# A change to a kernel

A Trainium2 kernel in raw Bass for eight cores. Each change is traced through the code before it is run; then its result is given, and at the end why.

## The inputs

From the reference program:

~~~python
kernel_name = 'mk_lm_tower_d1_tok_ids2048_r4_bf4629'
~~~

The reference program's inputs, by name, type and shape, before any split over the cores:

~~~text
x: int32 [16, 128]
L0_tok_E: float32 [32000, 128]
L0_tok_P: float32 [512, 128]
L0_attn_w_in: float32 [2560, 512]
L0_attn_w_out: float32 [512, 512]
L0_ffn_gate_W_packed: int32 [4096, 256]
L0_ffn_gate_scales: float32 [4096, 16]
L0_ffn_up_W_packed: int32 [4096, 256]
L0_ffn_up_scales: float32 [4096, 16]
L0_ffn_down_W_packed: int32 [512, 2048]
L0_ffn_down_scales: float32 [512, 128]
~~~

## The kernel

This version passes the check below.

~~~python
from contextlib import ExitStack
import concourse.bass as bass
from concourse import mybir
F32 = mybir.dt.float32
F16 = mybir.dt.float16
F8 = mybir.dt.float8e4
I32 = mybir.dt.int32
U32 = mybir.dt.uint32
U16 = mybir.dt.uint16
U8 = mybir.dt.uint8
ALU = mybir.AluOpType
ACT = mybir.ActivationFunctionType
AX_X = mybir.AxisListType.X
P = 128
CORES = 8
SEQS, SEQ_LEN = 16, 128
VOCAB, D_EMBED, D = 32000, 128, 512
MLP = 4096
HEAD_DIM, CHUNK = 32, 64
TT = SEQS // CORES
TOK = TT * SEQ_LEN
KT = D // P
CT = D // P
UNITS = 2
UC = CT // UNITS
UCP = UC * P
W = UC * TOK
Q, K, V, A, G = range(5)
RMS_EPS, LN_EPS = 1.1920928955078125e-07, 1e-05
A_LO, A_HI, PREFIX_LO = 0.6, 0.9995, 1e-06
GROUPS = 8
GW = MLP // GROUPS
MATS = 3
BLKS = 16
REP = P // BLKS
WORDS = 2 * GW
SLOTS = 4
PACKED_SLOTS = 3
STEPS = 2 * GROUPS
F_EXP, X_EXP, I_EXP = 12, 11, -11
CODE_UNIT = 64.0
PIECES = [(0, Q), (1, Q), (0, A), (0, K), (0, V), (1, A), (1, K), (1, V), (0, G), (1, G)]
PIECE_OF = {piece: i for i, piece in enumerate(PIECES)}
N_PIECES = len(PIECES)
WC_SLOTS = 5
FOLD_BANK, PIECE_BANK, PIECE_BANKS = 2, 4, 3
IOTA_BANK, PT_BANK, MEAN_BANK, EMB_BANK = 6, 5, 3, 4
RATE_BANK = SUM_BANK = WARM_BANK = 7
X2_BANK, GATE_BANK = 2, 4
WARM_FIRST, WARM_P = 6, 2
HEADS = P // HEAD_DIM
SUMS = UC * TT * HEADS
OUT_TILES = [(0, 0, D), (1, 0, D // 2), (1, D // 2, D // 2)]
FIRST_STEPS = 2
INTER_SLOTS, DOWN_LAG = 3, 2
def bank_of(i):
    return PIECE_BANK + i % PIECE_BANKS
class Steps:
    def __init__(self, eng, sem):
        self.eng, self.sem, self.n = eng, sem, 0
    def mark(self, instruction):
        instruction.then_inc(self.sem, 1)
        self.n += 1
        return self.n
    def wait(self, n):
        self.eng.wait_ge(self.sem, n)
    def run(self, instruction):
        self.wait(self.mark(instruction))
def lm_layer(nc, ids, table, p_rows, w_in, w_out, all_scales, packed, scale_parts, out):
    with ExitStack() as ctx:
        def sb(name, shape, dt):
            return ctx.enter_context(nc.sbuf_tensor(name, shape, dt))
        def sem(name):
            return ctx.enter_context(nc.semaphore(name))
        h = sb("h", [P, TT, D], F32)
        x2T = sb("x2T", [P, 2, KT, TOK], F16)
        xn2 = sb("xn2", [P, TT, 2, 2, P], F32)
        packed_sb = sb("packed_sb", [P, PACKED_SLOTS, MATS * WORDS], U8)
        codes = sb("codes", [P, 2, 2, MATS * WORDS], U8)
        sign = sb("sign", [P, MATS * WORDS], U8)
        scl = sb("scl", [P, 2, 2, MATS, GW], F16)
        wc = sb("wc", [P, WC_SLOTS, UCP], F32)
        w_out_sb = sb("w_out_sb", [P, CT, D], F32)
        w_elems = 2 * MATS * 2 * WORDS
        w0 = sb("w0", [P, w_elems], F16)
        w1 = sb("w1", [P, w_elems], F16)
        early = sb("early", [P, w_elems], F32)
        half = w_elems // 2
        slots = [t.rearrange("p (s m i w) -> p s m i w", s=2, m=MATS, i=2)
                 for t in (w0[:, :], w1[:, :], early[:, 0:half].bitcast(F16), early[:, half:].bitcast(F16))]
        at_p = N_PIECES * KT * UCP
        w_in_sb = early[:, 0:at_p].rearrange("p (j k c) -> p j k c", j=N_PIECES, k=KT)
        p_sb = early[:, at_p:at_p + D].rearrange("p (k e) -> p k e", k=KT)
        pc = early[:, at_p + D:at_p + 2 * D].rearrange("p (k e) -> p k e", k=KT)
        pt_sb = early[:, at_p + 2 * D:at_p + 3 * D]
        at_e = at_p + 3 * D
        emb = early[:, at_e:at_e + TT * P].rearrange("p (t e) -> p t e", t=TT)
        embs = early[:, at_e + TT * P:at_e + 2 * TT * P].rearrange("p (t e) -> p t e", t=TT)
        scales_sb = w1[:, 0:2 * MATS * GW].bitcast(F32).rearrange("p (m w) -> p m w", m=MATS)
        parts_sb = w1[:, 2 * MATS * GW:4 * MATS * GW].rearrange("p (s m w) -> p s m w", s=2, m=MATS)
        region = sb("region", [P, 8 * UNITS * W], F32)
        def unit_buffer(i):
            at = i * UNITS * W
            return region[:, at:at + UNITS * W].rearrange("p (u w) -> p u w", u=UNITS)
        tk, vs, sa, sg, qs, qr, mem, starts = (unit_buffer(i) for i in range(8))
        th = region[:, 0:2 * W].rearrange("p (b w) -> p b w", b=2)
        inter = region[:, 2 * W:(2 + INTER_SLOTS) * W].bitcast(F16)\
            .rearrange("p (b s w) -> p b s w", b=INTER_SLOTS, s=2)
        emb_t = sb("emb_t", [P, TOK], F32)
        embs_t = sb("embs_t", [P, TOK], F32)
        ident = sb("ident", [P, P], F32)
        iota = sb("iota", [P, P], F32)
        ones = sb("ones", [P, P], F32)
        mean = sb("mean", [P, P], F32)
        p_sum = sb("p_sum", [P, P], F32)
        head_mask = sb("head_mask", [P, HEADS], F32)
        rms = sb("rms", [P, UNITS, SUMS], F32)
        bias = sb("bias", [P, 4], F32)
        warm = sb("warm", [P, 4], F32)
        zeros = sb("zeros", [P, W], F16)
        ids_sb = sb("ids_sb", [P, TT], I32)
        ids_f = sb("ids_f", [P, 2, TT], F32)
        rows = sb("rows", [P, TT], I32)
        pmax = sb("pmax", [P, MATS], F32)
        gmax = sb("gmax", [P, MATS], F32)
        p2 = sb("p2", [P, MATS], F32)
        s_w = sb("s_w", [P, MATS], F32)
        s_up = sb("s_up", [P, MATS], F32)
        undo = sb("undo", [P, 4], F32)
        stats = sb("stats", [P, 2, TT, 6], F32)
        mv = sb("mv", [P, 2, TT, 2], F32)
        shift = sb("shift", [P, TT], F32)
        rstd = sb("rstd", [P, 2, TT], F32)
        ps = ctx.enter_context(nc.psum_tensor("ps", [P, 8, W], F32))
        ids_in, p_in, scales_in, w_out_in = sem("ids_in"), sem("p_in"), sem("scales_in"), sem("w_out_in")
        emb_in = [sem(f"emb_in{t}") for t in range(TT)]
        w_in_in = [sem(f"w_in_in{j}") for j in range(N_PIECES)]
        packed_in = [sem(f"packed_in{s}") for s in range(PACKED_SLOTS)]
        parts_stored, out_stored = sem("parts_stored"), sem("out_stored")
        scl_in = [sem(f"scl_in{s}") for s in range(2)]
        zeros_ready, ones_ready, iota_turned, ident_ready, mask_ready, rows_ready = (
            sem("zeros_ready"), sem("ones_ready"), sem("iota_turned"), sem("ident_ready"), sem("mask_ready"),
            sem("rows_ready"))
        p_summed, p_turned, pt_copied, mean_made, pc_ready = (
            sem("p_summed"), sem("p_turned"), sem("pt_copied"), sem("mean_made"), sem("pc_ready"))
        starts_zero, norm_ready, pool_zero, pmax_ready, gmax_ready, s_up_ready, scales_scaled, parts_ready, undo_ready = (
            sem("starts_zero"), sem("norm_ready"), sem("pool_zero"), sem("pmax_ready"), sem("gmax_ready"), sem("s_up_ready"), sem("scales_scaled"),
            sem("parts_ready"), sem("undo_ready"))
        emb_turned, emb_copied, h_made, var_ready, std_ready, embs_ready, embs_turned, embs_copied = (
            sem("emb_turned"), sem("emb_copied"), sem("h_made"), sem("var_ready"), sem("std_ready"),
            sem("embs_ready"), sem("embs_turned"), sem("embs_copied"))
        wc_made, wc_copied, piece_made = sem("wc_made"), sem("wc_copied"), sem("piece_made")
        q_squared, q_copied, sum_made, rms_ready, rms_inverted, rate_ready, rate_turned, q_normed = (
            sem("q_squared"), sem("q_copied"), sem("sum_made"), sem("rms_ready"), sem("rms_inverted"),
            sem("rate_ready"), sem("rate_turned"), sem("q_normed"))
        a_sig, k_tanh, v_copied, g_sig, y_ready = (
            sem("a_sig"), sem("k_tanh"), sem("v_copied"), sem("g_sig"), sem("y_ready"))
        attn_made, xn2_ready, x2_turned, x2_hi, x2_done, h_copied = (
            sem("attn_made"), sem("xn2_ready"), sem("x2_turned"), sem("x2_hi"), sem("x2_done"), sem("h_copied"))
        codes_ready, val_made, w_ready, step_used = (
            sem("codes_ready"), sem("val_made"), sem("w_ready"), sem("step_used"))
        gate_made, up_made, gelu_done, inter_ready, inter_hi, inter_done = (
            sem("gate_made"), sem("up_made"), sem("gelu_done"), sem("inter_ready"), sem("inter_hi"),
            sem("inter_done"))
        down_made, out_ready = sem("down_made"), sem("out_ready")
        dve_step = sem("dve_step")
        block = ctx.enter_context(nc.Block())
        def flat(ap):
            return ap.rearrange("p a b -> p (a b)")
        def turned(bank):
            return ps[:, bank, :].rearrange("p (k s) -> p k s", k=KT)
        def tile_tokens(t):
            return slice(t * SEQ_LEN, (t + 1) * SEQ_LEN)
        def unit_tokens(ap, t):
            return ap[:, t * UCP:(t + 1) * UCP]
        @block.sync
        def _(sp):
            def load_w_in(j):
                sp.dma_start(flat(w_in_sb[:, j]), w_in[j]).then_inc(w_in_in[j], 16)
            def load_packed(g):
                if g >= PACKED_SLOTS:
                    sp.wait_ge(codes_ready, g - PACKED_SLOTS + 1)
                sp.dma_start(packed_sb[:, g % PACKED_SLOTS, :], packed[g]).then_inc(packed_in[g % PACKED_SLOTS], 16)
            sp.dma_start(ids_sb[:, :], ids).then_inc(ids_in, 16)
            sp.dma_start(flat(p_sb), p_rows).then_inc(p_in, 16)
            load_w_in(0)
            sp.wait_ge(rows_ready, 1)
            load_w_in(1)
            sp.wait_ge(pool_zero, 1)
            sp.dma_start(flat(scales_sb), all_scales).then_inc(scales_in, 16)
            load_w_in(2)
            load_packed(0)
            load_w_in(3)
            load_packed(1)
            for j in range(4, N_PIECES):
                load_w_in(j)
            sp.dma_start(flat(w_out_sb), w_out).then_inc(w_out_in, 16)
            for g in range(2, GROUPS):
                load_packed(g)
            for i, (t, first, count) in enumerate(OUT_TILES):
                sp.wait_ge(out_ready, i + 1)
                sp.dma_start(out[t][:, first:first + count], h[:, t, first:first + count]).then_inc(out_stored, 16)
            sp.wait_ge(out_stored, 16 * len(OUT_TILES))
        @block.gpsimd
        def _(pool):
            def load_scales(g):
                src = scale_parts[g].unsqueeze(1).broadcast_to([BLKS, REP, 2 * MATS * GW])
                nc.gpsimd.dma_start(scl[:, g % 2].rearrange("p s m w -> p (s m w)"), src)\
                    .then_inc(scl_in[g % 2], 16)
            nc.gpsimd.memset(flat(starts), 0.0).then_inc(starts_zero, 1)
            pool.wait_ge(rows_ready, 1)
            for t in range(TT):
                nc.gpsimd.indirect_dma_start(
                    out=emb[:, t, :], out_offset=None, in_=table,
                    in_offset=bass.IndirectOffsetOnAxis(ap=rows[:, t:t + 1].bitcast(U32), axis=0),
                ).then_inc(emb_in[t], 16)
            nc.gpsimd.memset(gmax[:, :], 0.0).then_inc(pool_zero, 1)
            pool.wait_ge(pool_zero, 1)
            nc.gpsimd.partition_all_reduce(undo[:, 0:MATS], gmax[:, :], P,
                                           bass.bass_isa.ReduceOp.max).then_inc(pool_zero, 1)
            pool.wait_ge(pool_zero, 2)
            pool.wait_ge(pmax_ready, 1)
            nc.gpsimd.partition_all_reduce(gmax[:, :], pmax[:, :], P,
                                           bass.bass_isa.ReduceOp.max).then_inc(gmax_ready, 1)
            pool.wait_ge(parts_ready, 1)
            nc.gpsimd.dma_start(scale_parts.rearrange("g b w -> (g b) w"),
                                parts_sb.rearrange("p s m w -> p (s m w)")).then_inc(parts_stored, 16)
            pool.wait_ge(parts_stored, 16)
            load_scales(0)
            load_scales(1)
            for g in range(2, GROUPS):
                pool.wait_ge(w_ready, MATS * (g - 1))
                load_scales(g)
        @block.scalar
        def _(act):
            def convert(g, m):
                act.wait_ge(codes_ready, g + 1)
                if g == 1 and m == 0:
                    act.wait_ge(parts_stored, 16)
                if g == 2 and m == 0:
                    act.wait_ge(attn_made, TT)
                if g >= SLOTS and m == 0:
                    act.wait_ge(step_used, 2 * (g - SLOTS + 1))
                src = codes[:, g % 2].rearrange("p i (m w) -> p i m w", m=MATS)[:, :, m, :].bitcast(F8)
                nc.scalar.activation(slots[g % SLOTS][:, 1, m], src, ACT.Copy, scale=CODE_UNIT)\
                    .then_inc(val_made, 1)
            def piece(u, section):
                i = PIECE_OF[u, section]
                act.wait_ge(piece_made, i + 1)
                return ps[:, bank_of(i), :]
            def copy_emb(t):
                act.wait_ge(emb_turned, t + 1)
                nc.scalar.activation(emb_t[:, tile_tokens(t)], ps[:, EMB_BANK + t, 0:P], ACT.Copy)\
                    .then_inc(emb_copied, 1)
            def copy_embs(t):
                act.wait_ge(embs_turned, t + 1)
                nc.scalar.activation(embs_t[:, tile_tokens(t)], ps[:, EMB_BANK + t, 0:P], ACT.Copy)\
                    .then_inc(embs_copied, 1)
            def copy_wc(i):
                act.wait_ge(wc_made, i + 1)
                if i >= WC_SLOTS:
                    act.wait_ge(piece_made, i - WC_SLOTS + 1)
                nc.scalar.activation(wc[:, i % WC_SLOTS, :], ps[:, FOLD_BANK + i % 2, 0:UCP], ACT.Copy)\
                    .then_inc(wc_copied, 1)
            def first_std(t):
                act.wait_ge(var_ready, t + 1)
                nc.scalar.activation(rstd[:, 0, t:t + 1], mv[:, 0, t, 1:2], ACT.Sqrt, bias=bias[:, 1:2])\
                    .then_inc(std_ready, 1)
            def square(u):
                nc.scalar.activation(qr[:, u, :], piece(u, Q), ACT.Square).then_inc(q_squared, 1)
            def query(u):
                nc.scalar.activation(qs[:, u, :], piece(u, Q), ACT.Copy).then_inc(q_copied, 1)
            def rates(u):
                act.wait_ge(rms_inverted, 1)
                nc.scalar.activation(qr[:, u, :].rearrange("p (h e) -> p h e", e=HEAD_DIM),
                                     rms[:, u, :].unsqueeze(2).broadcast_to([P, SUMS, HEAD_DIM]), ACT.Copy)\
                    .then_inc(rate_ready, 1)
            def decay(u):
                nc.scalar.activation(sa[:, u, :], piece(u, A), ACT.Sigmoid, bias=bias[:, 0:1]).then_inc(a_sig, 1)
            def key(u):
                nc.scalar.activation(tk[:, u, :], piece(u, K), ACT.Tanh).then_inc(k_tanh, 1)
            def value(u):
                nc.scalar.activation(vs[:, u, :], piece(u, V), ACT.Copy).then_inc(v_copied, 1)
            def last_gate(t):
                act.wait_ge(piece_made, N_PIECES + t)
                src = ps[:, bank_of(N_PIECES - 1 + t), 0:UCP]
                nc.scalar.activation(unit_tokens(sg[:, 1, :], t), src, ACT.Sigmoid).then_inc(g_sig, 1)
            def second_std(t):
                act.wait_ge(var_ready, TT + t + 1)
                nc.scalar.activation(rstd[:, 1, t:t + 1], mv[:, 1, t, 1:2], ACT.Sqrt, bias=bias[:, 3:4],
                                     scale=2.0 ** (-2 * X_EXP)).then_inc(std_ready, 1)
            def second_norm(t):
                act.wait_ge(norm_ready, t + 1)
                for i in range(2):
                    src = ps[:, t, :].rearrange("p (b h r i) -> p i h b r", b=BLKS, h=2, i=2)[:, i]
                    dst = xn2[:, t, :, i, :].rearrange("p h (b r) -> p h b r", b=BLKS)
                    last = nc.scalar.activation(dst, src, ACT.Identity, bias=shift[:, t:t + 1],
                                                scale=rstd[:, 1, t:t + 1])
                last.then_inc(xn2_ready, 1)
            def x2_high(t):
                act.wait_ge(x2_turned, t + 1)
                nc.scalar.activation(x2T[:, 0, :, tile_tokens(t)], turned(X2_BANK + t), ACT.Copy).then_inc(x2_hi, 1)
            def copy_h(t):
                act.wait_ge(norm_ready, t + 1)
                nc.scalar.activation(h[:, t, :], ps[:, t, :], ACT.Copy).then_inc(h_copied, 1)
            def ffn_gelu(s):
                act.wait_ge(gate_made, s + 1)
                if s >= 2:
                    act.wait_ge(inter_done, s - 1)
                nc.scalar.activation(th[:, s % 2, :], ps[:, GATE_BANK + 2 * (s % 2), :], ACT.Gelu_apprx_tanh,
                                     scale=undo[:, 0:1]).then_inc(gelu_done, 1)
            def ffn_high(s):
                act.wait_ge(inter_ready, s + 1)
                if s >= INTER_SLOTS:
                    act.wait_ge(step_used, s - INTER_SLOTS + 1)
                nc.scalar.activation(inter[:, s % INTER_SLOTS, 0, :], th[:, s % 2, :], ACT.Copy).then_inc(inter_hi, 1)
            act.wait_ge(zeros_ready, 1)
            nc.scalar.activation(warm[:, 0:1], bias[:, 0:1], ACT.Sqrt)
            act.wait_ge(p_turned, 1)
            nc.scalar.activation(pt_sb, ps[:, PT_BANK, :], ACT.Copy).then_inc(pt_copied, 1)
            copy_wc(0)
            copy_emb(0)
            copy_emb(1)
            first_std(0)
            first_std(1)
            copy_wc(1)
            copy_embs(0)
            copy_embs(1)
            square(0)
            copy_wc(2)
            square(1)
            act.wait_ge(s_up_ready, 1)
            act.wait_ge(scales_in, 16)
            for m in range(MATS):
                nc.scalar.activation(parts_sb[:, 0, m, :], scales_sb[:, m, :], ACT.Copy, scale=s_up[:, m:m + 1])\
                    .then_inc(scales_scaled, 1)
            copy_wc(3)
            query(0)
            act.wait_ge(sum_made, UNITS)
            nc.scalar.activation(flat(rms[:, :, :]), ps[:, SUM_BANK, 0:UNITS * SUMS], ACT.Sqrt, bias=bias[:, 2:3],
                                 scale=1.0 / HEAD_DIM).then_inc(rms_ready, 1)
            query(1)
            copy_wc(4)
            nc.scalar.activation(warm[:, 1:2], bias[:, 0:1], ACT.Sigmoid)
            decay(0)
            rates(0)
            copy_wc(5)
            key(0)
            value(0)
            convert(0, 0)
            copy_wc(6)
            decay(1)
            rates(1)
            copy_wc(7)
            key(1)
            value(1)
            copy_wc(8)
            copy_wc(9)
            nc.scalar.activation(sg[:, 0, :], piece(0, G), ACT.Sigmoid).then_inc(g_sig, 1)
            for t in range(TT):
                last_gate(t)
            convert(0, 1)
            nc.scalar.activation(warm[:, 2:3], bias[:, 0:1], ACT.Sqrt)
            second_std(0)
            second_norm(0)
            x2_high(0)
            convert(0, 2)
            convert(1, 0)
            second_std(1)
            second_norm(1)
            x2_high(1)
            nc.scalar.activation(warm[:, 3:4], bias[:, 0:1], ACT.Gelu_apprx_tanh)
            for t in range(TT):
                copy_h(t)
            for s in range(STEPS):
                g = s // 2 + 1
                ffn_gelu(s)
                if s % 2 == 0 and g < GROUPS:
                    convert(g, 1)
                ffn_high(s)
                if s % 2 == 0 and g < GROUPS:
                    convert(g, 2)
                if s % 2 == 1 and g + 1 < GROUPS:
                    convert(g + 1, 0)
        @block.tensor
        def _(pe):
            def keep_warm(n):
                for _ in range(n):
                    nc.tensor.matmul(ps[:, WARM_BANK, :], zeros[:, 0:P], zeros[:, :], start=True, stop=True)
            def turn_emb(t):
                pe.wait_ge(emb_in[t], 16)
                nc.tensor.transpose(ps[:, EMB_BANK + t, 0:P], emb[:, t, :], ident[:, :]).then_inc(emb_turned, 1)
            def make_h(t):
                pe.wait_ge(emb_copied, t + 1)
                nc.tensor.matmul(ps[:, t, :], emb_t[:, tile_tokens(t)], pt_sb, start=True, stop=True)\
                    .then_inc(h_made, 1)
            def open_sum(t):
                pe.wait_ge(var_ready, t + 1)
                nc.tensor.matmul(ps[:, t, :], emb_t[:, tile_tokens(t)], pt_sb, start=True, stop=False)
            def turn_embs(t):
                pe.wait_ge(embs_ready, t + 1)
                nc.tensor.transpose(ps[:, EMB_BANK + t, 0:P], embs[:, t, :], ident[:, :]).then_inc(embs_turned, 1)
            def fold(i):
                pe.wait_ge(w_in_in[i], 16)
                if i >= 2:
                    pe.wait_ge(wc_copied, i - 1)
                for kt in range(KT):
                    last = nc.tensor.matmul(ps[:, FOLD_BANK + i % 2, 0:UCP], pc[:, kt, :], w_in_sb[:, i, kt, :],
                                            start=(kt == 0), stop=(kt == KT - 1))
                last.then_inc(wc_made, 1)
            def make_piece(i):
                pe.wait_ge(wc_copied, i + 1)
                for c in range(UC):
                    dst = ps[:, bank_of(i), :].rearrange("p (t c s) -> p c t s", t=TT, c=UC)[:, c]
                    last = nc.tensor.matmul(dst, wc[:, i % WC_SLOTS, c * P:(c + 1) * P],
                                            embs_t[:, :].rearrange("p (t s) -> p t s", t=TT), start=True, stop=True)
                last.then_inc(piece_made, 1)
            def make_last_piece(t):
                i = N_PIECES - 1
                for c in range(UC):
                    last = nc.tensor.matmul(ps[:, bank_of(i + t), c * P:(c + 1) * P],
                                            wc[:, i % WC_SLOTS, c * P:(c + 1) * P], embs_t[:, tile_tokens(t)],
                                            start=True, stop=True)
                last.then_inc(piece_made, 1)
            def sum_squares(u):
                pe.wait_ge(q_squared, u + 1)
                for ct in range(UC * TT):
                    at = u * SUMS + ct * HEADS
                    last = nc.tensor.matmul(ps[:, SUM_BANK, at:at + HEADS],
                                            qr[:, u, ct * P:(ct + 1) * P], head_mask[:, :], start=True, stop=True)
                last.then_inc(sum_made, 1)
            def turn_rates(u):
                pe.wait_ge(rate_ready, u + 1)
                if u:
                    pe.wait_ge(q_normed, u)
                for ct in range(UC * TT):
                    last = nc.tensor.transpose(ps[:, RATE_BANK, ct * P:(ct + 1) * P], qr[:, u, ct * P:(ct + 1) * P],
                                               ident[:, :])
                last.then_inc(rate_turned, 1)
            def project(u, t):
                for c in range(UC):
                    cc = UC * u + c
                    last = nc.tensor.matmul(ps[:, t, :], sg[:, u, (t * UC + c) * P:(t * UC + c + 1) * P],
                                            w_out_sb[:, cc, :], start=False, stop=(cc == CT - 1))
                return last
            def turn_x2(t):
                pe.wait_ge(xn2_ready, t + 1)
                for kt in range(KT):
                    nib, hf = kt // 2, kt % 2
                    last = nc.tensor.transpose(turned(X2_BANK + t)[:, kt, :], xn2[:, t, hf, nib, :], ident[:, :])
                last.then_inc(x2_turned, 1)
            def gate_up(s, first, count, m):
                g, nh, b = s // 2, s % 2, s % 2
                w = slots[g % SLOTS]
                terms = [(ws, xs, kt) for ws, xs in ((0, 0), (1, 0), (0, 1)) for kt in range(KT)]
                for i in range(2):
                    n = (2 * nh + i) * P
                    for j, (ws, xs, kt) in enumerate(terms):
                        if s == 0 and xs == 1 and kt == 0:
                            pe.wait_ge(x2_done, first // SEQ_LEN + 1)
                        at = (kt % 2) * GW + n
                        last = nc.tensor.matmul(
                            ps[:, GATE_BANK + 2 * b + m, i * TOK + first:i * TOK + first + count],
                            w[:, ws, m, kt // 2, at:at + P], x2T[:, xs, kt, first:first + count],
                            start=(j == 0), stop=(j == len(terms) - 1))
                return last
            def gate_up_step(s):
                for m, made in ((0, gate_made), (1, up_made)):
                    pe.wait_ge(w_ready, MATS * (s // 2) + m + 1)
                    if s >= 2 and m == 0:
                        pe.wait_ge(inter_ready, s - 1)
                    gate_up(s, 0, TOK, m).then_inc(made, 1)
            def down(s):
                g, nh, b = s // 2, s % 2, s % INTER_SLOTS
                w = slots[g % SLOTS]
                pe.wait_ge(inter_done, s + 1)
                if s == 0:
                    pe.wait_ge(h_copied, TT)
                if nh == 0:
                    pe.wait_ge(w_ready, MATS * (g + 1))
                for bank, (t, first, count) in enumerate(OUT_TILES):
                    for i in range(2):
                        for j, (xs, ws) in enumerate(((0, 0), (0, 1), (1, 0))):
                            at, col = i * TOK + t * P, nh * D + first
                            last = nc.tensor.matmul(ps[:, bank, 0:count], inter[:, b, xs, at:at + P],
                                                    w[:, ws, 2, i, col:col + count],
                                                    start=(s == 0 and i == 0 and j == 0),
                                                    stop=(s == STEPS - 1 and i == 1 and j == 2))
                    if s == STEPS - 1:
                        last.then_inc(down_made, 1)
                if s < STEPS - 1:
                    last.then_inc(step_used, 1)
            pe.wait_ge(ones_ready, 1)
            nc.tensor.matmul(ps[:, IOTA_BANK, 0:P], iota[0:1, :], ones[0:1, :], start=True, stop=True)\
                .then_inc(iota_turned, 1)
            pe.wait_ge(zeros_ready, 1)
            keep_warm(WARM_FIRST)
            pe.wait_ge(ident_ready, 1)
            pe.wait_ge(p_in, 16)
            for kt in range(KT):
                last = nc.tensor.transpose(ps[:, PT_BANK, kt * P:(kt + 1) * P], p_sb[:, kt, :], ident[:, :])
            last.then_inc(p_turned, 1)
            pe.wait_ge(p_summed, 1)
            nc.tensor.matmul(ps[:, MEAN_BANK, 0:P], mean[:, :], p_sum[:, :], start=True, stop=True)\
                .then_inc(mean_made, 1)
            keep_warm(WARM_P)
            pe.wait_ge(pc_ready, 1)
            fold(0)
            turn_emb(0)
            pe.wait_ge(pt_copied, 1)
            turn_emb(1)
            make_h(0)
            make_h(1)
            fold(1)
            turn_embs(0)
            turn_embs(1)
            fold(2)
            pe.wait_ge(embs_copied, TT)
            make_piece(0)
            make_piece(1)
            fold(3)
            pe.wait_ge(mask_ready, 1)
            sum_squares(0)
            make_piece(2)
            sum_squares(1)
            fold(4)
            fold(5)
            pe.wait_ge(q_copied, 1)
            make_piece(3)
            pe.wait_ge(q_copied, 2)
            make_piece(4)
            fold(6)
            turn_rates(0)
            pe.wait_ge(a_sig, 1)
            make_piece(5)
            fold(7)
            pe.wait_ge(k_tanh, 1)
            make_piece(6)
            pe.wait_ge(v_copied, 1)
            make_piece(7)
            turn_rates(1)
            fold(8)
            fold(9)
            pe.wait_ge(a_sig, 2)
            make_piece(8)
            pe.wait_ge(k_tanh, 2)
            pe.wait_ge(wc_copied, N_PIECES)
            make_last_piece(0)
            pe.wait_ge(v_copied, 2)
            make_last_piece(1)
            for t in range(TT):
                open_sum(t)
            pe.wait_ge(w_out_in, 16)
            pe.wait_ge(y_ready, 1)
            project(0, 0)
            pe.wait_ge(y_ready, 2)
            project(1, 0).then_inc(attn_made, 1)
            project(0, 1)
            turn_x2(0)
            pe.wait_ge(y_ready, 3)
            project(1, 1).then_inc(attn_made, 1)
            pe.wait_ge(x2_hi, 1)
            for m in range(2):
                pe.wait_ge(w_ready, m + 1)
                for s in range(FIRST_STEPS):
                    if m == 1 and s == FIRST_STEPS - 1:
                        turn_x2(1)
                    gate_up(s, 0, SEQ_LEN, m)
            pe.wait_ge(x2_hi, TT)
            for s in range(FIRST_STEPS):
                gate_up(s, SEQ_LEN, SEQ_LEN, 0).then_inc(gate_made, 1)
                gate_up(s, SEQ_LEN, SEQ_LEN, 1).then_inc(up_made, 1)
            for s in range(FIRST_STEPS, STEPS):
                gate_up_step(s)
                if s >= DOWN_LAG:
                    down(s - DOWN_LAG)
            for s in range(STEPS - DOWN_LAG, STEPS):
                down(s)
        @block.vector
        def _(dve):
            own = Steps(dve, dve_step)
            V_ = nc.vector
            at = {}
            def unpack_shift(g):
                if g >= 2:
                    dve.wait_ge(val_made, MATS * (g - 1))
                dve.wait_ge(packed_in[g % PACKED_SLOTS], 16 * (g // PACKED_SLOTS + 1))
                word = packed_sb[:, g % PACKED_SLOTS, :].bitcast(U32)
                low, high = (codes[:, g % 2, i, :].bitcast(U32) for i in range(2))
                at["high", g] = own.mark(V_.tensor_scalar(high, word, 2, 0x1C1C1C1C, ALU.logical_shift_right,
                                                          ALU.bitwise_and))
                own.mark(V_.tensor_scalar(low, word, 2, 0x1C1C1C1C, ALU.logical_shift_left, ALU.bitwise_and))
                at["sign", g] = own.mark(V_.tensor_scalar(sign[:, :].bitcast(U32), word, 4, 0x80808080,
                                                          ALU.logical_shift_left, ALU.bitwise_and))
            def unpack_join(g):
                word = packed_sb[:, g % PACKED_SLOTS, :].bitcast(U32)
                low, high = (codes[:, g % 2, i, :].bitcast(U32) for i in range(2))
                own.wait(at["high", g])
                V_.scalar_tensor_tensor(high, word, 0x80808080, high, ALU.bitwise_and, ALU.bitwise_or)
                own.wait(at["sign", g])
                V_.tensor_tensor(low, low, sign[:, :].bitcast(U32), ALU.bitwise_or).then_inc(codes_ready, 1)
            def unpack(g):
                unpack_shift(g)
                unpack_join(g)
            def by_half(ap):
                return ap.rearrange("p i (h w) -> p (i h) w", h=2)
            def scale_high(g, m):
                if m == 0:
                    dve.wait_ge(scl_in[g % 2], 16 * (g // 2 + 1))
                dve.wait_ge(val_made, MATS * g + m + 1)
                V_.tensor_tensor(by_half(slots[g % SLOTS][:, 0, m]), by_half(slots[g % SLOTS][:, 1, m]),
                                 scl[:, g % 2, 0, m, :].unsqueeze(1).broadcast_to([P, 4, GW]), ALU.mult)
            def scale_low(g, m):
                low = by_half(slots[g % SLOTS][:, 1, m])
                V_.tensor_tensor(low, low, scl[:, g % 2, 1, m, :].unsqueeze(1).broadcast_to([P, 4, GW]), ALU.mult)\
                    .then_inc(w_ready, 1)
            def scale_codes(g, m):
                scale_high(g, m)
                scale_low(g, m)
            def scale_factors():
                dve.wait_ge(gmax_ready, 1)
                own.run(V_.tensor_scalar(p2[:, :], gmax[:, :], 1e-30, None, ALU.max))
                bits = p2[:, :].bitcast(U32)
                own.run(V_.tensor_scalar(bits, bits, 0x7F800000, None, ALU.bitwise_and))
                own.run(V_.reciprocal(s_w[:, :], p2[:, :]))
                own.run(V_.tensor_scalar(s_w[:, :], s_w[:, :], 2.0 ** F_EXP, None, ALU.mult))
                V_.tensor_scalar(s_up[:, :], s_w[:, :], 1.0 + 2.0 ** -9, None, ALU.mult).then_inc(s_up_ready, 1)
            def scales_high():
                dve.wait_ge(scales_scaled, MATS)
                top = flat(parts_sb[:, 0]).bitcast(U16)
                at["scales"] = own.mark(V_.tensor_scalar(top, top, 0xFFFC, None, ALU.bitwise_and))
            def scales_low():
                own.wait(at["scales"])
                for m in range(MATS):
                    last = V_.scalar_tensor_tensor(parts_sb[:, 1, m, :], scales_sb[:, m, :], s_w[:, m:m + 1],
                                                   parts_sb[:, 0, m, :], ALU.mult, ALU.subtract)
                last.then_inc(parts_ready, 1)
            def undo_factors():
                dve.wait_ge(pool_zero, 2)
                own.mark(V_.tensor_scalar(undo[:, 0:1], p2[:, 0:1], 2.0 ** -(F_EXP + X_EXP), None, ALU.mult))
                own.mark(V_.tensor_scalar(undo[:, 1:2], s_w[:, 0:1], 2.0 ** (I_EXP - 2 * F_EXP - X_EXP), None,
                                          ALU.mult))
                own.run(V_.scalar_tensor_tensor(undo[:, 2:3], p2[:, 0:1], 2.0 ** (-I_EXP - F_EXP), p2[:, 1:2],
                                                ALU.mult, ALU.mult))
                V_.tensor_tensor(undo[:, 3:4], undo[:, 2:3], p2[:, 2:3], ALU.mult).then_inc(undo_ready, 1)
            def first_stats(t):
                dve.wait_ge(h_made, t + 1)
                own.run(V_.bn_stats(stats[:, 0, t, :], ps[:, t, :]))
                V_.bn_aggr(mv[:, 0, t, :], stats[:, 0, t, :]).then_inc(var_ready, 1)
            def scale_emb(t):
                dve.wait_ge(std_ready, t + 1)
                own.run(V_.reciprocal(rstd[:, 0, t:t + 1], rstd[:, 0, t:t + 1]))
                V_.tensor_scalar(embs[:, t, :], emb[:, t, :], rstd[:, 0, t:t + 1], None, ALU.mult)\
                    .then_inc(embs_ready, 1)
            def norm_q(u):
                dve.wait_ge(q_copied, u + 1)
                dve.wait_ge(rate_turned, u + 1)
                V_.tensor_tensor(qs[:, u, :], qs[:, u, :], ps[:, RATE_BANK, :], ALU.mult).then_inc(q_normed, 1)
            def copy_starts(u):
                dve.wait_ge(a_sig, u + 1)
                dve.wait_ge(starts_zero, 1)
                at["starts", u] = own.mark(V_.tensor_scalar(starts[:, u, ::CHUNK], sa[:, u, ::CHUNK], A_LO, A_HI,
                                                            ALU.max, ALU.min))
            def clamp_decay(u):
                own.wait(at["starts", u])
                at["decay", u] = own.mark(V_.tensor_scalar(sa[:, u, :], sa[:, u, :], A_LO, A_HI, ALU.max, ALU.min))
            def start_sequences(u):
                own.wait(at["decay", u])
                at["decay", u] = own.mark(V_.memset(sa[:, u, ::SEQ_LEN], 0.0))
            def scan_prefix(u):
                own.wait(at["decay", u])
                at["prefix", u] = own.mark(V_.tensor_tensor_scan(mem[:, u, :], sa[:, u, :], starts[:, u, :], 0.0,
                                                                 ALU.mult, ALU.max))
            def prefix(u):
                copy_starts(u)
                clamp_decay(u)
                start_sequences(u)
                scan_prefix(u)
            def key_value(u, part):
                keys = part(tk[:, u, :])
                dve.wait_ge(k_tanh, u + 1)
                dve.wait_ge(v_copied, u + 1)
                at["kv", u, part] = own.mark(V_.tensor_tensor(keys, keys, part(vs[:, u, :]), ALU.mult))
            def weigh_key_value(u, part):
                keys = part(tk[:, u, :])
                own.wait(at["prefix", u])
                own.wait(at["kv", u, part])
                at["kv", u, part] = own.mark(V_.scalar_tensor_tensor(keys, part(mem[:, u, :]), PREFIX_LO, keys,
                                                                     ALU.min, ALU.mult))
            def scan_memory(u, part):
                own.wait(at["kv", u, part])
                at["mem", u, part] = own.mark(V_.tensor_tensor_scan(part(mem[:, u, :]), part(sa[:, u, :]),
                                                                    part(tk[:, u, :]), 0.0, ALU.mult, ALU.add))
            def query_memory(u, part):
                memory = part(mem[:, u, :])
                own.wait(at["mem", u, part])
                dve.wait_ge(q_normed, u + 1)
                at["qm", u, part] = own.mark(V_.scalar_tensor_tensor(memory, memory, 1.0 / PREFIX_LO,
                                                                     part(qs[:, u, :]), ALU.mult, ALU.mult))
            def less_value(u, part):
                memory = part(mem[:, u, :])
                own.wait(at["qm", u, part])
                at["y", u, part] = own.mark(V_.tensor_tensor(memory, memory, part(vs[:, u, :]), ALU.subtract))
            def gate_memory(u, part, n):
                gate = part(sg[:, u, :])
                dve.wait_ge(g_sig, n)
                own.wait(at["y", u, part])
                at["g", u, part] = own.mark(V_.tensor_tensor(gate, gate, part(mem[:, u, :]), ALU.mult))
            def add_value(u, part):
                gate, v = part(sg[:, u, :]), part(vs[:, u, :])
                own.wait(at["g", u, part])
                V_.tensor_tensor(gate, gate, v, ALU.add).then_inc(y_ready, 1)
            def whole(ap):
                return ap
            def first_tile(ap):
                return unit_tokens(ap, 0)
            def second_tile(ap):
                return unit_tokens(ap, 1)
            def second_stats(t):
                dve.wait_ge(attn_made, t + 1)
                at["stats", t] = own.mark(V_.bn_stats(stats[:, 1, t, :], ps[:, t, :]))
            def second_variance(t):
                own.wait(at["stats", t])
                V_.bn_aggr(mv[:, 1, t, :], stats[:, 1, t, :]).then_inc(var_ready, 1)
            def norm_factors(t):
                dve.wait_ge(var_ready, TT + t + 1)
                dve.wait_ge(std_ready, TT + t + 1)
                own.run(V_.reciprocal(rstd[:, 1, t:t + 1], rstd[:, 1, t:t + 1]))
                V_.scalar_tensor_tensor(shift[:, t:t + 1], mv[:, 1, t, 0:1], -1.0, rstd[:, 1, t:t + 1],
                                        ALU.mult, ALU.mult).then_inc(norm_ready, 1)
            def x2_low(t):
                dve.wait_ge(x2_hi, t + 1)
                V_.tensor_tensor(x2T[:, 1, :, tile_tokens(t)], turned(X2_BANK + t), x2T[:, 0, :, tile_tokens(t)],
                                 ALU.subtract).then_inc(x2_done, 1)
            def ffn_up(s):
                dve.wait_ge(gelu_done, s + 1)
                dve.wait_ge(up_made, s + 1)
                b = s % 2
                V_.scalar_tensor_tensor(th[:, b, :], th[:, b, :], undo[:, 1:2], ps[:, GATE_BANK + 2 * b + 1, :],
                                        ALU.mult, ALU.mult).then_inc(inter_ready, 1)
            def ffn_low(s):
                dve.wait_ge(inter_hi, s + 1)
                i = s % INTER_SLOTS
                V_.tensor_tensor(inter[:, i, 1, :], th[:, s % 2, :], inter[:, i, 0, :], ALU.subtract)\
                    .then_inc(inter_done, 1)
            at["ones"] = own.mark(V_.memset(ones[:, :], 1.0))
            for i, value in enumerate((2.0, LN_EPS, RMS_EPS, LN_EPS * 2.0 ** (-2 * X_EXP))):
                V_.memset(bias[:, i:i + 1], value)
            own.wait(at["ones"])
            at["iota"] = own.mark(V_.tensor_tensor_scan(iota[:, :], ones[:, :], ones[:, :], 0.0, ALU.mult, ALU.add))
            own.wait(at["iota"])
            V_.memset(mean[:, :], 1.0 / D).then_inc(ones_ready, 1)
            V_.memset(zeros[:, :], 0.0).then_inc(zeros_ready, 1)
            dve.wait_ge(iota_turned, 1)
            own.run(V_.tensor_tensor(ident[:, :], iota[:, :], ps[:, IOTA_BANK, 0:P], ALU.is_equal))
            dve.wait_ge(ids_in, 16)
            own.run(V_.tensor_scalar(ids_f[:, 0, :], ids_sb[:, :], 0.0, float(VOCAB), ALU.is_lt, ALU.mult))
            own.run(V_.tensor_tensor(ids_f[:, 1, :], ids_f[:, 0, :], ids_sb[:, :], ALU.add))
            V_.tensor_scalar(rows[:, :], ids_f[:, 1, :], 0.0, float(VOCAB - 1), ALU.max, ALU.min)\
                .then_inc(rows_ready, 1)
            V_.tensor_reduce(head_mask[:, :], ident[:, :].rearrange("p (h e) -> p h e", e=HEAD_DIM), AX_X,
                             ALU.add).then_inc(mask_ready, 1)
            dve.wait_ge(mask_ready, 1)
            V_.memset(warm[:, 3:4], 0.0).then_inc(ident_ready, 1)
            dve.wait_ge(p_in, 16)
            V_.tensor_reduce(p_sum[:, :], p_sb.rearrange("p k e -> p e k"), AX_X, ALU.add).then_inc(p_summed, 1)
            dve.wait_ge(mean_made, 1)
            V_.tensor_tensor(pc, p_sb, ps[:, MEAN_BANK, 0:P].unsqueeze(1).broadcast_to([P, KT, P]), ALU.subtract)\
                .then_inc(pc_ready, 1)
            first_stats(0)
            first_stats(1)
            scale_emb(0)
            scale_emb(1)
            dve.wait_ge(scales_in, 16)
            V_.tensor_reduce(pmax[:, :], scales_sb, AX_X, ALU.max, apply_absolute_value=True).then_inc(pmax_ready, 1)
            unpack_shift(0)
            scale_factors()
            unpack_join(0)
            undo_factors()
            scales_high()
            scales_low()
            unpack_shift(1)
            dve.wait_ge(rms_ready, 1)
            V_.reciprocal(flat(rms[:, :, :]), flat(rms[:, :, :])).then_inc(rms_inverted, 1)
            unpack_join(1)
            prefix(0)
            norm_q(0)
            key_value(0, whole)
            weigh_key_value(0, whole)
            prefix(1)
            scan_memory(0, whole)
            query_memory(0, whole)
            less_value(0, whole)
            key_value(1, first_tile)
            weigh_key_value(1, first_tile)
            norm_q(1)
            scan_memory(1, first_tile)
            query_memory(1, first_tile)
            gate_memory(0, whole, 1)
            less_value(1, first_tile)
            add_value(0, whole)
            gate_memory(1, first_tile, 2)
            add_value(1, first_tile)
            key_value(1, second_tile)
            weigh_key_value(1, second_tile)
            scan_memory(1, second_tile)
            query_memory(1, second_tile)
            second_stats(0)
            second_variance(0)
            less_value(1, second_tile)
            norm_factors(0)
            gate_memory(1, second_tile, 3)
            add_value(1, second_tile)
            scale_high(0, 0)
            scale_low(0, 0)
            x2_low(0)
            scale_high(0, 1)
            second_stats(1)
            second_variance(1)
            scale_low(0, 1)
            norm_factors(1)
            scale_high(0, 2)
            x2_low(1)
            scale_low(0, 2)
            dve.wait_ge(undo_ready, 1)
            for s in range(STEPS):
                g = s // 2 + 1
                if s % 2 == 0 and g < GROUPS:
                    scale_codes(g, 0)
                if s % 2 == 1 and g + 1 < GROUPS:
                    unpack(g + 1)
                ffn_up(s)
                if g < GROUPS:
                    scale_codes(g, 1 + s % 2)
                ffn_low(s)
            for bank, (t, first, count) in enumerate(OUT_TILES):
                dve.wait_ge(down_made, bank + 1)
                columns = h[:, t, first:first + count]
                V_.scalar_tensor_tensor(columns, ps[:, bank, 0:count], undo[:, 3:4], columns, ALU.mult, ALU.add)\
                    .then_inc(out_ready, 1)
def kernel(x, L0_tok_E, L0_tok_P, L0_attn_w_in, L0_attn_w_out, L0_ffn_gate_W_packed, L0_ffn_gate_scales,
           L0_ffn_up_W_packed, L0_ffn_up_scales, L0_ffn_down_W_packed, L0_ffn_down_scales):
    import numpy as np
    import concourse.bacc as bacc
    from concourse.bass_utils import run_bass_kernel_spmd
    def array(a):
        return np.asarray(a)
    def hidden_columns(a):
        a = a.reshape((GROUPS, BLKS, 2, REP, 2) + a.shape[1:])
        return np.moveaxis(a, (2, 4, 1, 3), (-4, -3, -2, -1)).reshape((GROUPS,) + a.shape[5:] + (GW,))
    def words(a):
        return np.swapaxes(a.reshape(a.shape[:-1] + (BLKS, 2, REP)), -3, -2).reshape(a.shape[:-1] + (2, P))
    def codes(w):
        return array(w).astype(np.uint8)
    def up_words(w):
        w = hidden_columns(words(codes(w)))
        return w.transpose(0, 2, 1, 3).reshape(GROUPS, P, WORDS)
    def up_scales(s):
        return hidden_columns(array(s))
    def down_words(w):
        w = words(codes(w).reshape(D, GROUPS, GW // 2))
        return w.transpose(1, 3, 2, 0).reshape(GROUPS, P, WORDS)
    def down_scales(s):
        return array(s).reshape(D, GROUPS, BLKS).transpose(1, 2, 0)
    w_in = array(L0_attn_w_in).reshape(5, UNITS, UCP, KT, P)
    shared = {
        "table": array(L0_tok_E),
        "p_rows": array(L0_tok_P).reshape(KT, P, D_EMBED).transpose(1, 0, 2).reshape(P, KT * D_EMBED),
        "w_in": np.stack([w_in[section, u].transpose(2, 1, 0).reshape(P, KT * UCP)
                          for u, section in PIECES]),
        "w_out": array(L0_attn_w_out).T.reshape(CT, P, D).transpose(1, 0, 2).reshape(P, CT * D),
        "all_scales": np.stack([a.reshape(P, GW) for a in (
            up_scales(L0_ffn_gate_scales), up_scales(L0_ffn_up_scales), down_scales(L0_ffn_down_scales))],
            axis=1).reshape(P, MATS * GW),
        "packed": np.stack([up_words(L0_ffn_gate_W_packed), up_words(L0_ffn_up_W_packed),
                            down_words(L0_ffn_down_W_packed)], axis=2).reshape(GROUPS, P, MATS * WORDS),
    }
    shared = {k: np.ascontiguousarray(v) for k, v in shared.items()}
    ids = array(x).reshape(CORES, TT, SEQ_LEN)
    in_maps = [{"ids": np.ascontiguousarray(ids[core].T), **shared} for core in range(CORES)]
    nc = bacc.Bacc("TRN2", target_bir_lowering=False, num_devices=CORES)
    aps = [nc.dram_tensor(k, v.shape, mybir.dt.from_np(v.dtype), kind="ExternalInput").ap()
           for k, v in in_maps[0].items()]
    scale_parts = nc.dram_tensor("scale_parts", (GROUPS, BLKS, 2 * MATS * GW), F16, kind="Internal").ap()
    out = nc.dram_tensor("out", (TT, SEQ_LEN, D), F32, kind="ExternalOutput").ap()
    lm_layer(nc, *aps, scale_parts, out)
    result = run_bass_kernel_spmd(nc, in_maps, core_ids=list(range(CORES)))
    return np.concatenate([result.results[core]["out"] for core in range(CORES)], axis=0)
~~~

## The check

Each version is built for the chip and then run in the instruction-level simulator with its race detector on. The run must end, and the outputs must be finite and agree with the reference within bounds. A version can fail by a data race, a semaphore race, a deadlock, NaN or inf, wrong values, a read of memory that it has not written, or a refusal by the build. The simulator fills memory that was never written with NaN and refuses most reads of bytes that still belong to an earlier tile.

## Change 1, to the kernel above

~~~diff
--- before.py
+++ after.py
@@ -44,7 +44,8 @@
 N_PIECES = len(PIECES)
 WC_SLOTS = 5
 FOLD_BANK, PIECE_BANK, PIECE_BANKS = 2, 4, 3
-IOTA_BANK, PT_BANK, MEAN_BANK, EMB_BANK = 6, 5, 3, 4
+IOTA_BANK, SPARE_BANK, LAST_BANK, PT_BANK, MEAN_BANK, EMB_BANK = 6, 0, 1, 5, 3, 4
+SPARE_FIRST = 100
 RATE_BANK = SUM_BANK = WARM_BANK = 7
 X2_BANK, GATE_BANK = 2, 4
 WARM_FIRST, WARM_P = 6, 2
@@ -121,6 +122,8 @@
         ids_sb = sb("ids_sb", [P, TT], I32)
         ids_f = sb("ids_f", [P, 2, TT], F32)
         rows = sb("rows", [P, TT], I32)
+        past = sb("past", [P, TT], F32)
+        last_row = sb("last_row", [1, P], F32)
         pmax = sb("pmax", [P, MATS], F32)
         gmax = sb("gmax", [P, MATS], F32)
         p2 = sb("p2", [P, MATS], F32)
@@ -133,6 +136,7 @@
         rstd = sb("rstd", [P, 2, TT], F32)
         ps = ctx.enter_context(nc.psum_tensor("ps", [P, 8, W], F32))
         ids_in, p_in, scales_in, w_out_in = sem("ids_in"), sem("p_in"), sem("scales_in"), sem("w_out_in")
+        last_in, last_spread, emb_ready = sem("last_in"), sem("last_spread"), sem("emb_ready")
         emb_in = [sem(f"emb_in{t}") for t in range(TT)]
         w_in_in = [sem(f"w_in_in{j}") for j in range(N_PIECES)]
         packed_in = [sem(f"packed_in{s}") for s in range(PACKED_SLOTS)]
@@ -314,6 +318,7 @@
                 if s >= INTER_SLOTS:
                     act.wait_ge(step_used, s - INTER_SLOTS + 1)
                 nc.scalar.activation(inter[:, s % INTER_SLOTS, 0, :], th[:, s % 2, :], ACT.Copy).then_inc(inter_hi, 1)
+            nc.scalar.dma_start(last_row[:, :], table[VOCAB - 1:VOCAB, :]).then_inc(last_in, 16)
             act.wait_ge(zeros_ready, 1)
             nc.scalar.activation(warm[:, 0:1], bias[:, 0:1], ACT.Sqrt)
             act.wait_ge(p_turned, 1)
@@ -388,7 +393,7 @@
                 for _ in range(n):
                     nc.tensor.matmul(ps[:, WARM_BANK, :], zeros[:, 0:P], zeros[:, :], start=True, stop=True)
             def turn_emb(t):
-                pe.wait_ge(emb_in[t], 16)
+                pe.wait_ge(emb_ready, t + 1)
                 nc.tensor.transpose(ps[:, EMB_BANK + t, 0:P], emb[:, t, :], ident[:, :]).then_inc(emb_turned, 1)
             def make_h(t):
                 pe.wait_ge(emb_copied, t + 1)
@@ -493,8 +498,13 @@
             pe.wait_ge(ones_ready, 1)
             nc.tensor.matmul(ps[:, IOTA_BANK, 0:P], iota[0:1, :], ones[0:1, :], start=True, stop=True)\
                 .then_inc(iota_turned, 1)
+            nc.tensor.matmul(ps[:, SPARE_BANK, 0:TT], iota[0:1, :],
+                             iota[0:1, SPARE_FIRST:SPARE_FIRST + TT], start=True, stop=True).then_inc(iota_turned, 1)
             pe.wait_ge(zeros_ready, 1)
             keep_warm(WARM_FIRST)
+            pe.wait_ge(last_in, 16)
+            nc.tensor.matmul(ps[:, LAST_BANK, 0:P], ones[0:1, :], last_row[:, :],
+                             start=True, stop=True).then_inc(last_spread, 1)
             pe.wait_ge(ident_ready, 1)
             pe.wait_ge(p_in, 16)
             for kt in range(KT):
@@ -643,6 +653,11 @@
                 own.run(V_.scalar_tensor_tensor(undo[:, 2:3], p2[:, 0:1], 2.0 ** (-I_EXP - F_EXP), p2[:, 1:2],
                                                 ALU.mult, ALU.mult))
                 V_.tensor_tensor(undo[:, 3:4], undo[:, 2:3], p2[:, 2:3], ALU.mult).then_inc(undo_ready, 1)
+            def take_last_row(t):
+                dve.wait_ge(emb_in[t], 16)
+                dve.wait_ge(last_spread, 1)
+                V_.copy_predicated(emb[:, t, :], past[:, t:t + 1].bitcast(U32).broadcast_to([P, P]),
+                                   ps[:, LAST_BANK, 0:P]).then_inc(emb_ready, 1)
             def first_stats(t):
                 dve.wait_ge(h_made, t + 1)
                 own.run(V_.bn_stats(stats[:, 0, t, :], ps[:, t, :]))
@@ -650,6 +665,7 @@
             def scale_emb(t):
                 dve.wait_ge(std_ready, t + 1)
                 own.run(V_.reciprocal(rstd[:, 0, t:t + 1], rstd[:, 0, t:t + 1]))
+                dve.wait_ge(emb_ready, t + 1)
                 V_.tensor_scalar(embs[:, t, :], emb[:, t, :], rstd[:, 0, t:t + 1], None, ALU.mult)\
                     .then_inc(embs_ready, 1)
             def norm_q(u):
@@ -756,8 +772,11 @@
             dve.wait_ge(ids_in, 16)
             own.run(V_.tensor_scalar(ids_f[:, 0, :], ids_sb[:, :], 0.0, float(VOCAB), ALU.is_lt, ALU.mult))
             own.run(V_.tensor_tensor(ids_f[:, 1, :], ids_f[:, 0, :], ids_sb[:, :], ALU.add))
-            V_.tensor_scalar(rows[:, :], ids_f[:, 1, :], 0.0, float(VOCAB - 1), ALU.max, ALU.min)\
-                .then_inc(rows_ready, 1)
+            own.run(V_.tensor_scalar(past[:, :], ids_f[:, 1, :], float(VOCAB - 1), None, ALU.is_gt))
+            dve.wait_ge(iota_turned, 2)
+            own.run(V_.copy_predicated(ids_f[:, 1, :], past[:, :].bitcast(U32),
+                                       ps[:, SPARE_BANK, 0:TT]))
+            V_.tensor_scalar(rows[:, :], ids_f[:, 1, :], 0.0, None, ALU.max).then_inc(rows_ready, 1)
             V_.tensor_reduce(head_mask[:, :], ident[:, :].rearrange("p (h e) -> p h e", e=HEAD_DIM), AX_X,
                              ALU.add).then_inc(mask_ready, 1)
             dve.wait_ge(mask_ready, 1)
@@ -767,6 +786,8 @@
             dve.wait_ge(mean_made, 1)
             V_.tensor_tensor(pc, p_sb, ps[:, MEAN_BANK, 0:P].unsqueeze(1).broadcast_to([P, KT, P]), ALU.subtract)\
                 .then_inc(pc_ready, 1)
+            take_last_row(0)
+            take_last_row(1)
             first_stats(0)
             first_stats(1)
             scale_emb(0)
~~~

### Trace

1. The diff, hunk by hunk.
 - Constants: `SPARE_BANK` = 0, `LAST_BANK` = 1, `SPARE_FIRST` = 100.
 - New SBUF `past` [128, 2] F32 and `last_row` [1, 128] F32.
 - New semaphores `last_in`, `last_spread`, `emb_ready`.
 - Scalar queue: a leading DMA of `table[VOCAB - 1:VOCAB, :]` into `last_row`.
 - `turn_emb` waits on `emb_ready` in place of `emb_in[t]`.
 - PE: a matmul into bank 0 (second `iota_turned` increment) and a matmul into bank 1 (`last_spread`).
 - DVE: `take_last_row(t)` rewrites part of `emb`; `scale_emb` gains a wait; the row computation loses its upper clamp and gains `past` plus a predicated copy; two `take_last_row` calls precede `first_stats`.

2. Space. In bytes per partition: `h`, `x2T`, `xn2` 12288; `packed_sb` 9216; `codes` 12288; `sign` 3072; `scl` 12288; `wc` 5120; `w_out_sb` 8192; `w0`, `w1` 49152; `early` 49152; `region` 32768. That is 193536. `emb_t` and `embs_t` add 2048, the five 128-column matrices 2560, `zeros` 1024, and the small buffers under 1 KiB, giving about 200000. The new 520 bytes leave it well under the about 208 KiB usable that the Trainium skill gives on its SBUF page. The semaphores stay near ninety, against the 256 on the core, of which some are reserved.

3. Spare rows. `iota` is a running sum of ones, so `iota[0, p]` = p + 1. The new matmul has K = 1, M = 128, N = 2, and gives out[p, j] = (p + 1)(101 + j). Its first values are 101 and 102; at p = 63 they are 6464 and 6528; the last are 12928 and 13056. All lie below 32000. Both operands exist before use, because `ones_ready` rides on a memset issued after `own.wait(at["iota"])`. Both start at partition 0 and the output is 8 bytes of one bank, so the shapes are legal.

4. Can a gather index now leave the table, with `ALU.min` gone? `ids_f[:, 1, :]` is the id, plus 32000 where negative. `past` is 1.0 exactly where that exceeds 31999. Id 31999 gives 0.0 and keeps its row; id 32000 gives 1.0 and takes a spare row. A value still negative is raised by `ALU.max` with 0.0. Every index therefore lies in [0, 31999], all being small integers exact in fp32.

5. DVE hazards in that block. `past` is written under `own.run`, so it completes before the predicated copy. That copy overwrites `ids_f[:, 1, :]`, also under `own.run`, before `rows` is computed. Each `Steps.run` waits for the count it has just marked, so the additional marks shift the numbers consistently. The mask is the bits 0x3F800000 or 0, viewed as U32, so true is nonzero. Data comes from PSUM and the mask from SBUF: one PSUM tensor input, with everything starting at partition 0. The quadrant hang rule is not met.

6. Can `dve.wait_ge(iota_turned, 1)` be met by the wrong increment? Both increments come from PE matmuls, and the Trainium skill's TensorE page says matmuls complete in program order. Value 1 means bank 6 is written; value 2 means bank 0 is too. While DVE reads bank 6 for `ident`, PE may write bank 0: different banks, no collision.

7. Bank 0 next. DVE reads it before `rows_ready`. The next PE write there is `make_h(0)`, behind `emb_copied` 1, behind `emb_turned` 1, behind `emb_ready` 1. The latter comes from a DVE instruction issued after the bank 0 copy was waited for. PE's intermediate writes go to banks 7, 1, 5, 3, 7, 2, 4, 5. Closed.

8. Bank 1. The matmul of `ones[0:1, :]` with `last_row` broadcasts the row: out[p, e] = 1.0 × table[31999, e]. `last_row` is filled under `last_in` 16, the full DMA increment, and only partition 0 is read. Its readers are `take_last_row(0)` and `(1)`, after `last_spread` 1. During the second read PE may run `turn_emb(0)` into bank 4, ACT may read banks 2, 4 or 5. `make_h(1)` writes bank 1, yet `turn_emb(1)`, which waits for `emb_ready` 2, precedes it in the PE queue, and `emb_copied` 2 follows from it. `make_h(0)` is also behind `turn_emb(1)`. No access to bank 1 is loose.

9. `emb` now has two writers. The gather lands whole at `emb_in[t]` 16; DVE waits for it before the predicated copy, so DMA and DVE are ordered. PE's wait on `emb_in` disappeared: is the DMA still ordered before the transpose? `emb_ready` t + 1 rides on the copy that waited for the gather, and for t = 0 the value 1 comes only from the first copy. `scale_emb(0)` waits for 1 and `scale_emb(1)` for 2, covering the same-engine read-after-write that DVE's drain does not make safe. `embs` is a separate slice of `early`. The mask `past[:, t:t + 1]` broadcasts to [128, 128] with step 0, matching both other operands, and nothing rewrites it.

10. Values. A token with id ≥ 32000 formerly gathered row 31999; it now gathers a spare row and then receives row 31999 in all 128 columns. Other tokens keep the gathered row. The fp32 product by 1.0 with K = 1 adds only zeros besides, so `h` and `embs` both see the intended row.

11. A cycle? DVE needs `iota_turned` 2 for `rows_ready`; PE issues that matmul directly after the first, waiting only on `ones_ready`. PE then waits on `zeros_ready` and `last_in`; the latter comes from a DMA issued first on ACT with no wait. `ident_ready` needs `mask_ready` only. `take_last_row(0)` needs `emb_in[0]`, which the gather gives after `rows_ready`, and `last_spread`, already ahead in PE. PE's `fold(0)` needs `pc_ready`, issued by DVE before `take_last_row`, and `w_in_in[0]`, loaded without `rows_ready`. `first_stats(0)` needs `h_made`, behind `emb_ready` 2, already issued. ACT meets `copy_wc(0)` before `copy_emb(0)`, and neither depends on a later DVE step. No cycle forms.

12. Weighing. The riskiest new access is the predicated rewrite of `emb`; it is closed by `dve.wait_ge(emb_in[t], 16)` before it and `pe.wait_ge(emb_ready, t + 1)` after it. The residual doubt is the builder's acceptance of the predicated copy with PSUM data and a step-0 mask; the Trainium skill states no rule against either. The forecast is a pass.

Verdict before the run: it passes the check (chance of passing: 86 in 100).

### Result

The version passed the check. It also gave the right result on a Trainium2 chip.

## Why change 1 passed

A near version failed with a data race:

~~~text
PsumBankConflict: PSUM bank conflict (core 0): DVE READ(ps) and the earlier PE WRITE(ps) both use PSUM bank 6, partitions 0-31, and nothing orders them: the earlier instruction is PE instruction #2 and engine DVE is only synchronized with PE instructions through #1.
Prior Instruction I-372 :  PE Matmult out=[dt.float32@ps_set+3200:[[4096, 128], [1, 2]]] in=[dt.float32@iota_set+100:[[128, 1], [1, 2]], dt.float32@iota_set:[[128, 1], [1, 128]]] start_tensor_calc=True stop_tensor_calc=True tile_size=(32, 128) tile_position=(0, 0)  update:S[iota_turned]++1
[cut]
~~~

From that version to this one:

~~~diff
--- before.py
+++ after.py
@@ -45,8 +45,6 @@
 WC_SLOTS = 5
 FOLD_BANK, PIECE_BANK, PIECE_BANKS = 2, 4, 3
-IOTA_BANK = LAST_BANK = 6
-SPARE_AT, LAST_AT = P, 2 * P
+IOTA_BANK, SPARE_BANK, LAST_BANK, PT_BANK, MEAN_BANK, EMB_BANK = 6, 0, 1, 5, 3, 4
 SPARE_FIRST = 100
-PT_BANK, MEAN_BANK, EMB_BANK = 5, 3, 4
 RATE_BANK = SUM_BANK = WARM_BANK = 7
 X2_BANK, GATE_BANK = 2, 4
@@ -501,10 +499,10 @@
             nc.tensor.matmul(ps[:, IOTA_BANK, 0:P], iota[0:1, :], ones[0:1, :], start=True, stop=True)\
                 .then_inc(iota_turned, 1)
-            nc.tensor.matmul(ps[:, IOTA_BANK, SPARE_AT:SPARE_AT + TT], iota[0:1, :],
+            nc.tensor.matmul(ps[:, SPARE_BANK, 0:TT], iota[0:1, :],
                              iota[0:1, SPARE_FIRST:SPARE_FIRST + TT], start=True, stop=True).then_inc(iota_turned, 1)
             pe.wait_ge(zeros_ready, 1)
             keep_warm(WARM_FIRST)
             pe.wait_ge(last_in, 16)
-            nc.tensor.matmul(ps[:, LAST_BANK, LAST_AT:LAST_AT + P], ones[0:1, :], last_row[:, :],
+            nc.tensor.matmul(ps[:, LAST_BANK, 0:P], ones[0:1, :], last_row[:, :],
                              start=True, stop=True).then_inc(last_spread, 1)
             pe.wait_ge(ident_ready, 1)
@@ -660,5 +658,5 @@
                 dve.wait_ge(last_spread, 1)
                 V_.copy_predicated(emb[:, t, :], past[:, t:t + 1].bitcast(U32).broadcast_to([P, P]),
-                                   ps[:, LAST_BANK, LAST_AT:LAST_AT + P]).then_inc(emb_ready, 1)
+                                   ps[:, LAST_BANK, 0:P]).then_inc(emb_ready, 1)
             def first_stats(t):
                 dve.wait_ge(h_made, t + 1)
@@ -778,5 +776,5 @@
             dve.wait_ge(iota_turned, 2)
             own.run(V_.copy_predicated(ids_f[:, 1, :], past[:, :].bitcast(U32),
-                                       ps[:, IOTA_BANK, SPARE_AT:SPARE_AT + TT]))
+                                       ps[:, SPARE_BANK, 0:TT]))
             V_.tensor_scalar(rows[:, :], ids_f[:, 1, :], 0.0, None, ALU.max).then_inc(rows_ready, 1)
             V_.tensor_reduce(head_mask[:, :], ident[:, :].rearrange("p (h e) -> p h e", e=HEAD_DIM), AX_X,
~~~

The easiest break is between PE's new spare-row matmul and DVE's building of `ident`. DVE waits only `dve.wait_ge(iota_turned, 1)` before reading `ps[:, IOTA_BANK, 0:P]`. PE issues the second matmul straight after the first with no wait, so its write can overlap that read.

`IOTA_BANK, SPARE_BANK, LAST_BANK, PT_BANK, MEAN_BANK, EMB_BANK = 6, 0, 1, 5, 3, 4` keeps them apart: the write goes to bank 0, the read stays in bank 6.

The near version had `IOTA_BANK = LAST_BANK = 6` and wrote `ps[:, IOTA_BANK, SPARE_AT:SPARE_AT + TT]`, disjoint columns of the same bank. The message names PE instruction #2, which writes two elements at offset 3200 = 6 × 512 + 128, with DVE synchronized only through #1. The DVE instruction is cut, but it can only be the `ident` read: DVE makes no other read of bank 6 before `dve.wait_ge(iota_turned, 2)`, which would have synchronized it through #2. The rule is the PSUM page's: two engines may not use one bank and 32-partition quadrant at once, whatever the columns.

Banks 0 and 1 bring no new overlap. DVE reads bank 0 after `dve.wait_ge(iota_turned, 2)`, and bank 1 after `last_spread`. The `make_h` writes to both follow `turn_emb(1)`, which waits for `emb_ready` 2.

The trace in hindsight. The forecast was right. Step 6 decided it: it set the bank 6 read after `iota_turned` 1 beside the unwaited second PE write and closed it by "different banks, no collision", exactly the pair the near version ran together. Steps 7 and 8 closed banks 0 and 1 against `make_h`. No step's conclusion proves false here, though step 11's "`ident_ready` needs `mask_ready` only" is loose: DVE's queue also puts it behind `ids_in` and `iota_turned` 2, and no cycle follows because neither of those waits on `ident_ready`. Step 12 ranked the rewrite of `emb` as the riskiest access; the near run shows the bank placement was at least as exposed. The open doubt of step 12, a predicated copy with PSUM data and a step-0 mask, is settled: the build accepted it, and the chip run gave the right result.

To carry over. When a matmul is added with no wait behind one whose first semaphore count releases a reader on another engine, check that its output shares no PSUM bank and 32-partition quadrant with that reader's, since disjoint columns of one bank still conflict.
